# A change to a kernel

A Trainium2 kernel in raw Bass. Each change is traced through the code before it is run; then its result is given, and at the end why.

## The inputs

From the reference program:

~~~python
kernel_name = 'mk_metaformer_d4_conv_nchw256_r4_1cf09a'
~~~

The reference program's inputs, by name, type and shape:

~~~text
x: float32 [16, 64, 16, 16]
L0_conv_conv_up_w: float32 [32, 64, 3, 3]
L0_conv_conv_up_b: float32 [32]
L0_conv_centroids: float32 [32, 64]
L0_conv_upfc_w: float32 [64, 2048]
L0_conv_upfc_b: float32 [64]
L0_conv_t1_w: float32 [64, 128, 1, 1]
L0_conv_t1_b: float32 [64]
L0_conv_t2_w: float32 [64, 64, 1, 1]
L0_conv_t2_b: float32 [64]
L0_ffn_attention_mask: float32 [8, 1, 1, 1024]
L0_ffn_wr: float32 [64, 1]
L0_ffn_br: float32 [1]
L0_ffn_w1: float32 [64, 256]
L0_ffn_b1: float32 [256]
L0_ffn_w2: float32 [256, 64]
L0_ffn_b2: float32 [64]
L1_conv_w1: float32 [32, 64]
L1_conv_w2: float32 [64, 32]
L1_conv_w_enc: float32 [1, 64]
L1_conv_b_enc: float32 [1]
L1_ffn_gate_w: float32 [64, 16]
L1_ffn_gate_b: float32 [16]
L1_ffn_w1: float32 [16, 64, 128]
L1_ffn_w2: float32 [16, 64, 128]
L1_ffn_w3: float32 [16, 128, 64]
L2_conv_wq: float32 [128, 64]
L2_conv_wdw: float32 [64, 1, 3, 3]
L2_conv_wpw: float32 [256, 64]
L2_conv_wout: float32 [64, 128]
L2_conv_bout: float32 [64]
L2_ffn_Wr: float32 [64, 8]
L2_ffn_br: float32 [8]
L2_ffn_ln_g: float32 [8, 64]
L2_ffn_ln_b: float32 [8, 64]
L2_ffn_W1: float32 [8, 64, 256]
L2_ffn_b1: float32 [8, 256]
L2_ffn_W2: float32 [8, 256, 64]
L2_ffn_b2: float32 [8, 64]
L3_conv_w: float32 [64, 64, 3, 3]
L3_ffn_Wr: float32 [64, 8]
L3_ffn_br: float32 [8]
L3_ffn_W1: float32 [8, 64, 128]
L3_ffn_b1: float32 [8, 128]
L3_ffn_W2: float32 [8, 128, 64]
L3_ffn_b2: float32 [8, 64]
L3_ffn_gamma: float32 [64]
L3_ffn_beta: float32 [64]
~~~

## The kernel

This version passes the check below. Parts that the changes do not touch are left out, as marked.

~~~python
from contextlib import ExitStack, contextmanager
import concourse.bass as bass
from concourse import mybir
F32 = mybir.dt.float32
F32R = mybir.dt.float32r
I32 = mybir.dt.int32
ALU = mybir.AluOpType
ACT = mybir.ActivationFunctionType
X_AXIS = mybir.AxisListType.X
P = 128
B, C, H, W = 16, 64, 16, 16
PIX = H * W
TOK = B * PIX
NT = TOK // P
G = 4
TG = NT // G
BG = B // G
QG = BG // 2
CHUNK = 512
NCHUNK = TOK // CHUNK
PADW = W + 2
PADPIX = (H + 2) * PADW
# ... lines 23 to 30 left out
def build(nc, a, out):
    ctx = ExitStack()
    with ctx:
# ... lines 34 to 45 left out
        def sb(name, shape, dt=F32, region="all"):
            size = 4
            for d in shape[1:]:
                size *= d
            at = BASE[region] + used[region]
            used[region] += (size + 31) // 32 * 32
            assert used[region] <= SIZE[region], (name, region, used[region])
            place[name] = at
            return nc.alloc_sbuf_tensor_at(name, shape, dt, offset=at)
        def over(name, other, shape, dt=F32):
            return nc.alloc_sbuf_tensor_at(name, shape, dt, offset=place[other])
# ... lines 57 to 64 left out
        def signals(*counts):
            made = {}
            for total, names in counts:
                for name in names.split():
                    handle, base = free.pop(0) if free else (sem(name), 0)
                    made[name] = Signal(handle, base)
                    made[name].total = total
                    made[name].lead = 0
            return made
        def retire(made):
            free.extend((x.sem, x.base + x.total) for name, x in made.items() if name[0] != "x")
        ps = ctx.enter_context(nc.psum_tensor("ps", [P, 8, 512], F32))
        ident = sb("ident", [P, P])
# ... lines 78 to 81 left out
        X = sb("X", [P, NT, C])
        XIN = sb("XIN", [P, B // 2, PIX])
        U = sb("U", [P, NT, C])
        Y = XIN[:, :, :].rearrange("p q s -> p (q s)").rearrange("p (t c) -> p t c", c=C)
        tok_tmp = [sb(f"tok_tmp{i}", [P, TG, C]) for i in range(2)]
        tok_split = [sb(f"tok_split{i}", [P, TG, 2, C], F32R) for i in range(2)]
# ... lines 88 to 95 left out
        rstd = sb("rstd", [P, NT])
        nmean = sb("nmean", [P, NT])
        nmr = sb("nmr", [P, NT])
        n2 = sb("n2", [P, NT])
        n2b = sb("n2b", [P, NT])
# ... lines 101 to 106 stand in the diff
        logit = sb("logit", [P, TG, K0], region="early")
        logit_sub = sb("logit_sub", [P, TG, K0], region="early")
        logit_exp = sb("logit_exp", [P, TG, K0], region="early")
        assign = [sb(f"assign{i}", [P, TG, K0], region="early") for i in range(2)]
        R8 = [sb(f"R8_{i}", [P, TG]) for i in range(4)]
# ... lines 112 to 134 left out
        mlp_hid = [sb(f"mlp_hid{i}", [P, CHUNK], region="early") for i in range(2)]
        mlp_split = [sb(f"mlp_split{i}", [P, CHUNK], F32R, region="early") for i in range(2)]
# ... lines 137 to 187 left out
        out_sum = sb("out_sum", [P, 4, C], region="mid")
# ... lines 189 to 206 left out
        kv_in = [sb(f"kv_in{i}", [P, CHUNK], region="late") for i in range(2)]
# ... lines 208 to 227 left out
        w1_whole = over("w1_whole", "w1_6", [P, 2, E2, H2])
        w2_6 = sb("w2_6", [P, E2, 2, C], region="late")
        cw_buf = over("cw_buf", "disp_all", [C, 4, 9 * C])
        cw_raw, cw_q1, cq_lo, cq_hi = [cw_buf[:, i, :] for i in range(4)]
        cq_hi = cq_hi.bitcast(F32R)
        cw_q = sb("cw_q", [C, C * 9], region="mid")
        amax = [sb(f"amax{i}", [C, 1], region="mid") for i in range(4)]
# ... lines 235 to 242 stand in the diff
        bet = sb("bet", [P, C], region="last")
        w1_8raw = sb("w1_8raw", [P, E3, H3], region="last")
        w1_8 = sb("w1_8", [P, E3, 2, H3], F32R, region="last")
        w2_8 = sb("w2_8", [P, E3, C], region="last")
        b1_8 = sb("b1_8", [E3, H3], region="last")
# ... lines 248 to 250 left out
        im = [sb(f"im{i}", [B, E3], region="last") for i in range(8)]
        i1 = [sb(f"i1_{i}", [B, 1], region="last") for i in range(4)]
# ... lines 253 to 261 left out
        w1_pick = [sb(f"w1_pick{i}", [P, 2, H3], F32R, region="last") for i in range(8)]
        w2_pick = [sb(f"w2_pick{i}", [P, C], region="last") for i in range(8)]
        gelu_buf = [hid_buf[i // 2][:, (i % 2) * PIX:(i % 2 + 1) * PIX] for i in range(8)]
        sum_copy = [sb(f"sum_copy{i}", [P, PIX], region="last") for i in range(2)]
        class Chain:
            def __init__(self, eng, name):
                self.eng, self.sem, self.count, self.turn = eng, sem("chain_" + name), 0, None
            def link(self, ins):
# ... lines 270 to 273 left out
                else:
                    i, first, per = self.turn
                    self.eng.wait_ge(self.sem, i * per + (self.count - first * per))
            @contextmanager
            def loop(self, first, last, per):
                base = self.count
                with self.eng.Fori(first, last) as i:
                    self.turn = (i, first, per)
# ... lines 282 to 286 left out
        vlink, plink = vchain.link, pchain.link
# ... lines 288 to 293 left out
        def wdma(eng, key, dst, src):
# ... lines 295 to 297 left out
            with nc.allow_non_contiguous_dma(reason="small weights"):
                eng.dma_start(dst, src).then_inc(w_loaded[key][0], 16)
# ... lines 300 to 316 left out
        def consts_pool(pool):
# ... lines 318 to 323 left out
            for i in range(2):
                pool.memset(unit_tok[i][:, :, C:P], 1.0).then_inc(s["consts"], 1)
                pool.memset(padded_img[i][:, :, :].bitcast(F32), 0.0).then_inc(s["consts"], 1)
        NCONST = 7
        s_cu, s_t, s_fc = [[sem(f"w_{part}_{step}") for step in ("ps", "copied", "split")] for part in ("cu", "t", "fc")]
# ... lines 329 to 335 left out
        def xt_scalar(act):
            for g in range(G):
                act.wait_ge(s["xt_ps"], g + 1)
                act.activation(X[:, g * TG:(g + 1) * TG, :].rearrange("p t c -> p (t c)"), ps[:, 4 + g, :],
                               ACT.Copy).then_inc(s["xt_done"], 1)
# ... lines 341 to 357 left out
        def w0_scalar(act):
# ... lines 359 to 368 left out
            act.activation(centT[:, :], ps[0:C, 1, 3 * C:3 * C + K0], ACT.Copy).then_inc(s_t[1], 1)
        def fc_scalar(act):
            act.wait_ge(s_fc[0], 1)
            act.activation(fcT[:, :, :].rearrange("p j c -> p (j c)"), ps[:, 2:4, :].rearrange("p a b -> p (a b)"),
                           ACT.Copy).then_inc(s_fc[1], 1)
        def cu_vector(dve):
            dve.wait_ge(s_cu[1], 1)
            vlink(dve.tensor_copy(w_cu[:, :, 0, :], w_cu_t[:, :, :]))
            dve.tensor_tensor(w_cu[:, :, 1, :], w_cu_t[:, :, :], w_cu[:, :, 0, :].bitcast(F32), ALU.subtract).then_inc(s_cu[2], 1)
        def t_split_vector(dve):
# ... lines 379 to 384 left out
            dve.tensor_tensor(t2[:, 1, :], t2_t[:, :], t2[:, 0, :].bitcast(F32), ALU.subtract).then_inc(s_t[2], 1)
# ... lines 386 to 397 left out
        def ln_stats_of(dve, g, x_sem, var_sem, per=1):
            dve.wait_ge(*x_sem(per * (g + 1)))
            ln_stats(dve, g, X[:, g * TG:(g + 1) * TG, :], var_sem)
            dve.wait_ge(*var_sem(g + 1))
# ... lines 402 to 419 left out
        def ln_norm(act, g, rstd_sem, u_sem, src=X, dst=None, by_dve=TG // 2):
# ... lines 421 to 449 left out
        def chunk_norm(act, i, rstd_sem, u_sem, src=X, dst=U):
# ... lines 451 to 455 left out
        def chunk_splits(dve, u_sem, fs_sem, ps_sem, groups):
            for g in groups:
                dve.wait_ge(*u_sem(2 * g + 2))
                if g >= 2:
                    dve.wait_ge(*ps_sem(2 * (g - 1)))
                split(dve, tok_split[g % 2], U[:, g * TG:(g + 1) * TG, :], fs_sem)
        def ln_norm_vector(dve, g, rstd_sem, u_sem, src=X, dst=None, by_dve=TG // 2):
# ... lines 463 to 473 left out
        def split(dve, us, u, ready):
            vlink(dve.tensor_copy(us[:, :, 0, :], u))
            dve.tensor_tensor(us[:, :, 1, :], u, us[:, :, 0, :].bitcast(F32), ALU.subtract).then_inc(ready.sem, 1)
        def transpose_tiles(pe, us, banks, done):
            for t in range(TG):
                last = pe.transpose(ps[:, banks[t // 4], (t % 4) * P:(t % 4 + 1) * P],
                                    us[:, t, :, :].rearrange("p h c -> p (h c)").bitcast(F32), ident[:, :])
                if t % 4 == 3:
                    last.then_inc(done.sem, 1)
        def to_padded(act, bank, xp, qi, done, extra_wait=None):
            v = ps[:, bank, :].rearrange("p (h r y x) -> p h r y x", h=2, r=2, x=W)
            for half in range(2):
                dst = xp[:, 2 * qi:2 * qi + 2, :].rearrange("p r (y x) -> p r y x", x=PADW)
                last = act.activation(dst[:, :, 1 + half * 8:9 + half * 8, 1:1 + W], v[:, half, :, :, :], ACT.Copy)
            last.then_inc(done.sem, 1)
# ... lines 489 to 502 left out
        def c0_vector(dve):
# ... lines 504 to 509 left out
            def norm(g):
                sl = slice(g * TG, (g + 1) * TG)
                src = X[:, sl, :]
                xc, us, xs, xn = tok_tmp[g % 2], tok_split[g % 2], unit_split[g % 2], unit_tok[g % 2]
# ... lines 514 to 525 left out
            def soft(g):
# ... lines 527 to 531 left out
                dve.tensor_tensor(logit_sub[:, :, :], logit[:, :, :], bc(R8[0][:, :], K0), ALU.subtract).then_inc(m["c0_sub"].sem, 1)
# ... lines 533 to 548 left out
        def c0_scalar(act):
            act.wait_ge(s["consts"], NCONST)
            wwait(act, "b_cu")
            def move(g):
                for j in range(2):
                    act.wait_ge(*m["c0_ft_ps"](2 * g + j + 1))
                    act.activation(tokT[:, (2 * g + j) * 512:(2 * g + j + 1) * 512], ps[:, j, :], ACT.Copy).then_inc(m["c0_ft"].sem, 1)
                if g >= 2:
                    act.wait_ge(*m["c0_cv_ps"](2 * (g - 1)))
                for j in range(2):
                    act.wait_ge(*m["c0_xt_ps"](2 * g + j + 1))
                    to_padded(act, 2 + j, padded_img[g % 2], j, m["c0_xp"])
# ... lines 561 to 577 left out
        def c0_tensor(pe):
# ... lines 579 to 590 left out
            def conv(g):
                xp = padded_img[g % 2][:, :, :].rearrange("p b (y x) -> p b y x", x=PADW)
                for j in range(2):
                    pe.wait_ge(*m["c0_xp"](2 * g + j + 1))
                    if g == 0:
                        pe.wait_ge(s["xt_done"], G)
                        pe.wait_ge(s_cu[2], 1)
                    else:
                        pe.wait_ge(*m["c0_cv"](2 * (g - 1) + j + 1))
                    for t in range(9):
                        dy, dx = t // 3, t % 3
                        last = pe.matmul(ps[0:C, 4 + j, :], w_cu[:, t, :, :].rearrange("p h k -> p (h k)"),
                                         xp[:, 2 * j:2 * j + 2, dy:dy + H, dx:dx + W], start=(t == 0), stop=(t == 8))
                    last.then_inc(m["c0_cv_ps"].sem, 1)
            def logits_t(g):
                if g >= 1:
                    pe.wait_ge(*m["c0_sub"](g))
                for j in range(2):
                    pe.wait_ge(*m["c0_cv"](2 * g + j + 1))
                    for t in range(4):
                        half, r = t // 2, t % 2
                        c0 = r * PIX + half * P
# ... lines 613 to 632 left out
        def u_vector(dve):
            e0, e1, e2, e3 = [x[:, :, :] for x in clus]
# ... lines 635 to 639 left out
            dve.tensor_tensor(e2, e1, e1, ALU.mult).then_inc(m["u_sq"].sem, 1)
# ... lines 641 to 648 left out
            dve.tensor_reduce(clus_sum[0][:, :], e2, X_AXIS, ALU.add).then_inc(m["u_tot"].sem, 1)
# ... lines 650 to 712 left out
        def t_scalar(act):
            act.wait_ge(*m["u_vd"](1))
            for j in range(NCHUNK):
# ... lines 716 to 718 left out
                for r in range(2):
                    b = 2 * j + r
                    src = ps[:, 2 + j % 2, :].rearrange("p (h r s) -> p h r s", h=2, r=2)[:, :, r, :]
                    dst = mlp_hid[j % 2][:, :].rearrange("p (h r s) -> p h r s", h=2, r=2)[:, :, r, :]
                    last = act.activation(dst, src, ACT.Relu, bias=V[:, b:b + 1])
                last.then_inc(m["t_h"].sem, 1)
        def t_vector(dve):
            wwait(dve, "b_t2")
            def hs(j):
# ... lines 728 to 731 left out
                dve.tensor_tensor(mlp_split[j % 2][C:P, :], mlp_hid[j % 2][C:P, :], mlp_split[j % 2][C:P, :].bitcast(F32),
                                  ALU.subtract).then_inc(m["t_hs"].sem, 1)
# ... lines 734 to 765 left out
        def ln_vector(dve, rstd_sem, u_sem, fs_sem, ps_sem, extra=None, by_dve=TG // 2):
            for g in range(G):
# ... lines 768 to 771 left out
                split(dve, tok_split[g % 2], U[:, sl, :], fs_sem)
                if extra:
                    extra(g, sl)
        def ln_tensor(pe, fs_sem, ps_sem, ft_sem, first_wait=(), then=None):
            for g in range(G):
# ... lines 777 to 782 left out
                transpose_tiles(pe, tok_split[g % 2], (0, 1), ps_sem)
# ... lines 784 to 788 left out
        def ln_scalar(act, rstd_sem, u_sem, ps_sem, ft_sem, first_wait=(), sums=None, by_dve=TG // 2, then=None):
# ... lines 790 to 792 left out
            for g in range(G):
# ... lines 794 to 798 left out
                for j in (2 * g, 2 * g + 1):
                    act.wait_ge(*ps_sem(j + 1))
                    if sums is None:
                        act.activation(tokT[:, j * CHUNK:(j + 1) * CHUNK], ps[:, j % 2, :], ACT.Copy).then_inc(ft_sem.sem, 1)
                        continue
                    for r in range(2):
                        src, dst = [x.rearrange("p (h r s) -> p r h s", h=2, r=2)[:, r, :, :]
# ... lines 806 to 808 left out
        def f_pool(pool):
            ln_pool(pool, 1e-5, m["f_var"], m["f_rstd"])
            for g in range(G):
                sl = slice(g * TG, (g + 1) * TG)
                pool.wait_ge(*m["f_fs"](g + 1))
                pool.tensor_tensor(X[:, sl, :], X[:, sl, :], U[:, sl, :], ALU.add).then_inc(m["f_u"].sem, 1)
# ... lines 815 to 817 left out
        def f_vector(dve):
# ... lines 819 to 832 left out
            dve.tensor_scalar(tk[:, 0:PIX], tk[:, 0:PIX], -2.9e38, None, ALU.is_le).then_inc(m["f_mask"].sem, 1)
# ... lines 834 to 839 left out
            for g in range(G):
# ... lines 841 to 847 left out
                dve.tensor_tensor(X[:, sl, :], X[:, sl, :], Y[:, sl, :], ALU.add).then_inc(m["x2"].sem, 1)
# ... lines 849 to 851 left out
        def f_weights(dve):
            wwait(dve, "f1")
            vlink(dve.tensor_copy(f1[:, 0, :], f1_raw[:, :]))
            dve.tensor_tensor(f1[:, 1, :], f1_raw[:, :], f1[:, 0, :].bitcast(F32), ALU.subtract).then_inc(s_f1, 1)
        s_f1 = sem("f1_split")
        def f_scalar(act):
# ... lines 858 to 866 left out
            def move(j):
                act.wait_ge(*m["f_y_ps"](j + 1))
                if j >= 2:
                    act.wait_ge(*m["f_yt_ps"](j - 1))
                act.activation(ffn_outT[j % 2][:, :], ps[0:C, 4 + j % 2, :], ACT.Copy).then_inc(m["f_y"].sem, 1)
# ... lines 872 to 877 left out
        def f_tensor(pe):
# ... lines 879 to 903 left out
            def back(j):
                pe.wait_ge(*m["f_y"](j + 1))
                if j == 6:
                    pe.wait_ge(*m["f_yb"](1))
                for t in range(4):
                    o = (j % 2) * 4 + t
                    last = pe.transpose(ps[:, YB[j // 2], o * C:(o + 1) * C], ffn_outT[j % 2][:, t * P:(t + 1) * P], ident[0:C, 0:C])
                last.then_inc(m["f_yt_ps"].sem, 1)
# ... lines 912 to 1041 left out
        def router_logits(dve, mm, rts, half, ne, bias, bank, rescale=None):
# ... lines 1043 to 1052 left out
            dve.tensor_tensor(rt[1], rt[0], bc(r[0], ne), ALU.subtract).then_inc(mm["sub"].sem, 1)
        def router_top2(dve, mm, rts, half, ne, step):
# ... lines 1055 to 1057 left out
            if step == 0:
                dve.wait_ge(*mm["exp"](half + 1))
# ... lines 1060 to 1085 left out
        def router_scalar(act, mm, rts, half):
            act.wait_ge(*mm["sub"](half + 1))
            act.activation(rts[half][2], rts[half][1], ACT.Exp).then_inc(mm["exp"].sem, 1)
        def router_move(act, mm, half, bank):
            act.wait_ge(*mm["dt_ps"](half + 1))
            act.activation(disp_rows[:, half * 2 * P:(half + 1) * 2 * P], ps[:, bank, 0:2 * P], ACT.Copy).then_inc(mm["dt"].sem, 1)
        def router_store(sp, mm, ne, chunks, half, stored):
            rows, per = 4 * ne, P // (4 * ne)
            dram = disp_dram[0 if ne == E1 else 1]
            sp.wait_ge(*mm["dt"](half + 1))
            for j in chunks:
                at = j % per * rows
                sp.dma_start(dram[j].rearrange("e (t s) -> t e s", s=P),
                             disp_rows[at:at + rows, j // per * P:(j // per + 1) * P]).then_inc(stored, 16)
            sp.wait_ge(stored, 16 * (chunks[-1] + 1))
        def router_load(sp, mm, ne, i, landed):
            pairs = ne // 4
            dram = disp_dram[0 if ne == E1 else 1]
            for k in range(2):
                if i >= 1:
                    sp.wait_ge(*mm["w"](2 + (i - 1) * 2 * pairs + (k + 1) * pairs))
                for r in range(2):
                    src = dram[i, r * 2 * pairs + k * pairs:r * 2 * pairs + (k + 1) * pairs, :]
                    sp.dma_start(disp_all[r * C:(r + 1) * C, k, 0:pairs, :],
                                 src.unsqueeze(0).to_broadcast([C, pairs, CHUNK])).then_inc(landed[k], 16)
        def add_weighed(pool, mm, pairs, between):
            pool.sem_inc(mm["acc"].sem, 1)
            per = pairs - 1
            for i in range(NCHUNK):
                for p in range(1, pairs):
                    pool.wait_ge(*mm["w"](2 + i * pairs + p + 1))
                    if p >= 2:
                        pool.wait_ge(*mm["acc"](1 + i * per + p - 1))
                    pool.tensor_tensor(out_acc[:, :], out_acc[:, :], weighed[p % 2], ALU.add).then_inc(mm["acc"].sem, 1)
                    between(i, p)
        def weigh_wait(dve, mm, pairs, landed, i, p):
            per = pairs - 1
# ... lines 1123 to 1127 left out
            elif p <= 2:
                dve.wait_ge(*mm["acc"](i * per + 2 - p))
            else:
                dve.wait_ge(*mm["acc"](i * per + p - 1))
# ... lines 1132 to 1152 left out
        def e1_weights_vector(dve):
# ... lines 1154 to 1156 left out
            dve.tensor_tensor(gw2[:, 1, :], gw[:, :], gw2[:, 0, :].bitcast(F32), ALU.subtract).then_inc(s_gw, 1)
        def e1_weights_scalar(act, step):
# ... lines 1159 to 1161 left out
            act.activation(w12[:, 0, k, 4 * i:4 * i + 4, :], w12_raw[:, k, 4 * i:4 * i + 4, :], ACT.Copy).then_inc(s_w12h, 1)
        def e1_weights_pool(pool):
            for k in range(2):
                for i in range(4):
                    sl = slice(4 * i, 4 * i + 4)
                    pool.wait_ge(s_w12h, 4 * k + i + 1)
                    pool.tensor_tensor(w12[:, 1, k, sl, :], w12_raw[:, k, sl, :], w12[:, 0, k, sl, :].bitcast(F32),
                                       ALU.subtract).then_inc(s_w12, 1)
        def e1_pool(pool):
            ln_pool(pool, 1e-5, e1["var"], e1["rstd"])
            hmask_pool(pool)
            def between(i, p):
                if i == 0 or (i == 1 and p == 1):
                    e = (PAIRS1 - 1) * i + p - 1
                    pool.wait_ge(*prep["hi"](e + 1))
                    pool.tensor_tensor(w1_6[:, 1, e, :], w1_whole[:, 1, e, :], w1_6[:, 0, e, :].bitcast(F32),
                                       ALU.subtract).then_inc(prep["lo"].sem, 1)
# ... lines 1179 to 1182 left out
        def experts_sum(dve, mm, i):
            dve.wait_ge(*mm["t_ps"](i + 2))
            dve.tensor_reduce(out_sum[:, :, :], ps[:, 7, :].rearrange("p (t h c) -> p t c h", h=2, c=C), X_AXIS,
                              ALU.add).then_inc(mm["ta"].sem, 1)
        def experts_add(dve, mm, i):
            dve.wait_ge(*mm["ta"](i + 2))
            xs = X[:, bass.ts(i, 4), :]
            dve.tensor_tensor(xs, xs, out_sum[:, :, :], ALU.add).then_inc(mm["x"].sem, 1)
# ... lines 1191 to 1214 left out
        def prep_ln(act):
            act.wait_ge(*prep["filled"](1))
            act.activation(lng[:, :], ps[:, 4, AT_LNG:AT_LNG + E2], ACT.Copy)
            act.activation(lnb[:, :], ps[0:C, 4, AT_LNB:AT_LNB + E2], ACT.Copy).then_inc(prep["ln"].sem, 1)
# ... lines 1219 to 1240 left out
        def prep_scalar(act, e):
# ... lines 1242 to 1247 left out
            else:
                act.activation(w1_6[:, 0, f, :], w1_raw[:, f, :], ACT.Copy, scale=lng[:, f:f + 1]).then_inc(prep["hi"].sem, 1)
        def e1_vector(dve):
# ... lines 1251 to 1254 left out
            dve.sem_inc(mm["ta"].sem, 1)
# ... lines 1256 to 1324 left out
        def e1_tensor(pe):
# ... lines 1326 to 1367 left out
            def back(i):
                pe.wait_ge(*mm["acc"](1 + (i + 1) * (PAIRS1 - 1)))
                pe.wait_ge(*mm["ta"](i + 1))
                for t in range(4):
                    last = pe.transpose(ps[:, 7, t * P:(t + 1) * P], out_acc[:, t * P:(t + 1) * P], ident[:, :])
                last.then_inc(mm["t_ps"].sem, 1)
# ... lines 1374 to 1400 left out
        def quantise(dve, step):
            if step == 0:
                wwait(dve, "cw")
# ... lines 1404 to 1435 left out
        def d_vector(dve):
            dve.wait_ge(*m["d_hm"](3))
            def q_center(g):
# ... lines 1439 to 1443 left out
                for j in range(2):
                    dve.tensor_tensor(q_logit[:, 4 * j:4 * j + 4, :].rearrange("p t (h d) -> p (t h) d", d=DH),
                                      ps[:, 2 + j, :].rearrange("p (t d) -> p t d", d=DH),
                                      bc(qr[0][:, j * 32:(j + 1) * 32], DH), ALU.subtract).then_inc(m["d_ql"].sem, 1)
# ... lines 1448 to 1490 left out
        def e2_front(dve, g):
            ln_norm_vector(dve, g, e2["rstd"], e2["xu"])
            if g >= 2:
                dve.wait_ge(*e2["ft_ps"](2 * (g - 1)))
            split(dve, tok_split[g % 2], U[:, g * TG:(g + 1) * TG, :], e2["fs"])
        def d_scalar(act):
            def padded(g):
                if g >= 2:
                    act.wait_ge(*m["d_cv_ps"](2 * (g - 1)))
# ... lines 1500 to 1509 left out
            def q_move(g):
                for j in range(2):
                    act.wait_ge(*m["d_qt_ps"](2 * g + j + 1))
                    act.activation(q_T[:, (2 * g + j) * CHUNK:(2 * g + j + 1) * CHUNK], ps[:, j, :], ACT.Copy).then_inc(m["d_qt"].sem, 1)
            def kd(j):
                act.wait_ge(*m["d_cv_ps"](j + 1))
                if j >= 2:
                    act.wait_ge(*m["d_v_ps"](j - 1))
                act.activation(kv_in[j % 2][:, :], ps[:, 4, :], ACT.Copy).then_inc(m["d_kd"].sem, 1)
            def kexp(j):
# ... lines 1520 to 1522 left out
                act.activation(v_tok[j % 2][:, :, :].rearrange("p t c -> p (t c)"), ps[:, 6, :], ACT.Copy).then_inc(m["d_v"].sem, 1)
# ... lines 1524 to 1529 left out
            def kt(j):
                act.wait_ge(*m["d_kt_ps"](j + 1))
                act.activation(k_tok[j % 2][:, :, :].rearrange("p t c -> p (t c)"), ps[:, 7, :], ACT.Copy).then_inc(m["d_kt"].sem, 1)
# ... lines 1533 to 1554 left out
        def d_tensor(pe):
            pe.wait_ge(*e1["ta"](NCHUNK + 1))
# ... lines 1557 to 1572 left out
            def conv(j):
                g, jj = j // 2, j % 2
                xp = padded_img[g % 2][:, :, :].rearrange("p b (y x) -> p b y x", x=PADW)
                pe.wait_ge(*m["d_xp"](j + 1))
                if j >= 1:
                    pe.wait_ge(*m["d_kd"](j))
                for t in range(9):
                    dy, dx = t // 3, t % 3
                    last = pe.matmul(ps[:, 4, :], wdw[:, t, :, :].rearrange("p h c -> p (h c)"),
                                     xp[:, 2 * jj:2 * jj + 2, dy:dy + H, dx:dx + W], start=(t == 0), stop=(t == 8))
                last.then_inc(m["d_cv_ps"].sem, 1)
# ... lines 1584 to 1659 left out
        U2 = 2 * E2
        PAIRS2 = E2 // 2
        EXPERT2 = [t // 4 + PAIRS2 * (t % 4 // 2) for t in range(U2)]
        e2 = signals((G, "var rstd xu once fs"), (G, "lg_ps"), (1, "sub exp top dt_ps dt"), (NCHUNK, "ft_ps ft x"),
                     (4 + NCHUNK * U2, "act"), (NCHUNK * U2, "h_ps"), (2 + NCHUNK * PAIRS2, "o_ps w"),
                     (1 + NCHUNK * (PAIRS2 - 1), "acc"), (1 + NCHUNK, "t_ps ta"))
        e2["o_ps"].lead = 2
# ... lines 1667 to 1685 left out
            sp.wait_ge(*e1["x"](NCHUNK))
            wdma(sp, "e2w2", w2_6[:, :, :, :], a["L2_ffn_W2"].rearrange("e (h p) o -> p e h o", p=P))
        def e2_pool(pool):
            wwait(pool, "datt")
            for g in range(G):
                sl = slice(g * TG, (g + 1) * TG)
                pool.wait_ge(*m["d_u"](2 * g + 2))
                pool.tensor_tensor(X[:, sl, :], X[:, sl, :], bcm(b_o[:, :], TG), ALU.add).then_inc(m["d_xo"].sem, 1)
            for g in (0, 1):
                ln_twice_rstd(pool, g, 1e-5, e2["var"], e2["rstd"])
            ln_once_rstd(pool, 0, 1e-5, e2["once"])
            for g in (2, 3):
                ln_twice_rstd(pool, g, 1e-5, e2["var"], e2["rstd"])
            for g in (1, 2, 3):
                ln_once_rstd(pool, g, 1e-5, e2["once"])
            def between(i, p):
                if i == 0 and p == 1:
                    pool.wait_ge(*m["q_i8hi"](1))
                    pool.tensor_tensor(w1_8[:, :, 1, :], w1_8raw[:, :, :], w1_8[:, :, 0, :].bitcast(F32), ALU.subtract).then_inc(m["q_i8lo"].sem, 1)
                if i >= 1 and p == 1:
                    chunk_rstd(pool, i - 1, eps_c, m["q_var"], m["q_rstd"])
            add_weighed(pool, e2, PAIRS2, between)
            chunk_rstd(pool, NCHUNK - 1, eps_c, m["q_var"], m["q_rstd"])
        def taps_tensor(pe, u):
            wv = cw_q[:, :].rearrange("o (c t) -> o t c", t=9)
            if u == 1:
                pe.wait_ge(*m["d_cw"](1))
                for t in range(8):
                    last = pe.matmul(ps[0:C, 7, t * C:(t + 1) * C], wv[:, t, :], ident[0:C, 0:C], is_transpose=True)
                last.then_inc(m["q_wps"].sem, 1)
            if u == 9:
                pe.wait_ge(*m["q_tap"](1))
                pe.matmul(ps[0:C, 7, 0:C], wv[:, 8, :], ident[0:C, 0:C], is_transpose=True).then_inc(m["q_wps2"].sem, 1)
            if u == 15:
                pe.wait_ge(*m["q_w"](1))
        def taps_vector(dve, u):
            if u in (4, 6):
                h = (u - 4) // 2
                if h == 0:
                    dve.wait_ge(*m["q_wps"](1))
                last = dve.tensor_copy(cw_t[h * C:(h + 1) * C, 0:8, :], ps[0:C, 7, :].rearrange("p (t o) -> p t o", o=C))
                if h == 1:
                    last.then_inc(m["q_tap"].sem, 1)
# ... lines 1729 to 1739 stand in the diff
            dve.sem_inc(mm["ta"].sem, 1)
            def rescale(dve, r1, r2):
                dve.wait_ge(*mm["once"](G))
                vlink(dve.tensor_tensor(r8[6][:, :], vpe[:, :], rstd[:, :], ALU.mult))
                vlink(dve.tensor_tensor(r8[7][:, :], r8[6][:, :], rn[:, :], ALU.mult))
# ... lines 1745 to 1753 left out
            def chunk(i, prev):
                for p in range(PAIRS2):
# ... lines 1756 to 1760 left out
                    elif prev is not None:
# ... lines 1762 to 1764 left out
                    if p == 1:
                        experts_finish(dve, mm, prev)
                        for step in range(STEPS):
                            chunk_stats(dve, prev, X, m["q_var"], step)
            chunk(0, None)
# ... lines 1770 to 1776 stand in the diff
        def e2_scalar(act):
            mm = e2
            for g in range(G):
                for j in (2 * g, 2 * g + 1):
                    act.wait_ge(*mm["ft_ps"](j + 1))
                    act.activation(tokT[:, j * CHUNK:(j + 1) * CHUNK], ps[:, j % 2, :], ACT.Copy).then_inc(mm["ft"].sem, 1)
# ... lines 1783 to 1787 left out
            def chunk(i, prev):
                for u in range(U2):
                    act.wait_ge(*mm["h_ps"](i * U2 + (u + 1)))
# ... lines 1791 to 1795 left out
                    if u == 12 and prev is None:
                        wwait(act, "i8")
                        act.activation(w1_8[:, :, 0, :], w1_8raw[:, :, :], ACT.Copy).then_inc(m["q_i8hi"].sem, 1)
                    if u == 15 and prev is not None:
                        chunk_norm(act, prev, m["q_rstd"], m["q_u"])
# ... lines 1801 to 1803 left out
            chunk_norm(act, NCHUNK - 1, m["q_rstd"], m["q_u"])
        def e2_tensor(pe):
            mm = e2
            ln_tensor(pe, mm["fs"], mm["ft_ps"], mm["ft"], then=lambda g: router_tensor(pe, g, gw2_6, E2, 7, mm["lg_ps"]))
            def hidden(i, u):
                e, h = EXPERT2[u], u % 2
                pe.wait_ge(*mm["act"](i * U2 + (u + 1)))
                for part in range(2):
                    last = pe.matmul(ps[:, u % 4, :], w1_6[:, part, e, h * P:(h + 1) * P], tokT[:, bass.ts(i, CHUNK)],
# ... lines 1813 to 1817 left out
            def outp(i, p):
                pe.wait_ge(*mm["act"](i * U2 + (4 * p + 8)))
# ... lines 1820 to 1826 left out
            def chunk(i, prev):
                for p in range(PAIRS2):
# ... lines 1829 to 1836 left out
                    elif prev is not None:
# ... lines 1838 to 1840 left out
                    if p == 1 and prev is not None:
                        back(prev)
            def back(i):
                pe.wait_ge(*mm["acc"](1 + (i + 1) * (PAIRS2 - 1)))
                pe.wait_ge(*mm["ta"](i + 1))
                for t in range(4):
                    last = pe.transpose(ps[:, 7, t * P:(t + 1) * P], out_acc[:, t * P:(t + 1) * P], ident[:, :])
                last.then_inc(mm["t_ps"].sem, 1)
            chunk(0, None)
            for i in range(1, NCHUNK):
                chunk(i, i - 1)
# ... lines 1852 to 1929 stand in the diff
                       (1, "i_mean i_lg_ps i_l i_e i_rw i_ld_ps i_l2 i_e2 i_w i_we i_top i_tr_ps i_tr i_bc_ps i_ready"),
                       (4 + NU, "i_h"), (8 + NU, "i_y_ps"), (NU, "i_h_ps i_ws"), (2 + NCHUNK, "i_yc i_t_ps i_z"))
        m.update(sig8)
        CAP = -(-TOK * 5 // 4 // E3)
# ... lines 1934 to 1945 left out
        def i_pool(pool):
            ln_pool(pool, 1e-5, m["i_var"], m["i_rstd"])
            wwait(pool, "i8")
            for g in range(G):
                sl = slice(g * TG, (g + 1) * TG)
                pool.wait_ge(*m["i_fs"](g + 1))
                pool.tensor_tensor(X[:, sl, :], X[:, sl, :], bcm(bet[:, :], TG), ALU.add).then_inc(m["i_xb"].sem, 1)
            ln_pool(pool, 1e-5, m["z_var"], m["z_rstd"])
        HB, SUM, BACK = (2, 3, 4, 5), (6, 1), (7, 0)
        def i_vector(dve):
# ... lines 1956 to 1958 left out
            dve.tensor_scalar(mean8[:, :], tsum[:, :], 1.0 / PIX, None, ALU.mult).then_inc(m["i_mean"].sem, 1)
            dve.wait_ge(*m["i_lg_ps"](1))
            vlink(dve.tensor_tensor(im[0][:, :], ps[0:B, 3, 0:E3], br_8[:, :], ALU.add))
            vlink(dve.tensor_reduce(i1[0][:, :], im[0][:, :], X_AXIS, ALU.max))
            dve.tensor_scalar(im[1][:, :], im[0][:, :], i1[0][:, :], None, ALU.subtract).then_inc(m["i_l"].sem, 1)
            dve.wait_ge(*m["i_e"](1))
            vlink(dve.tensor_reduce(i1[0][:, :], im[2][:, :], X_AXIS, ALU.add))
# ... lines 1966 to 1968 left out
            vlink(dve.tensor_scalar(im[4][:, :], ps[0:B, 3, 0:E3], float(PIX), None, ALU.mult))
# ... lines 1970 to 1973 left out
            dve.tensor_scalar(im[1][:, :], im[0][:, :], i1[0][:, :], None, ALU.subtract).then_inc(m["i_l2"].sem, 1)
# ... lines 1975 to 1989 left out
            dve.tensor_tensor(i1[0][:, :], i1[3][:, :], i1[2][:, :], ALU.subtract).then_inc(m["i_w"].sem, 1)
# ... lines 1991 to 2010 left out
            dve.wait_ge(*m["q_i8lo"](1))
# ... lines 2012 to 2038 left out
            for g in range(G):
# ... lines 2040 to 2043 left out
                ln_norm_vector(dve, g, m["z_rstd"], m["z_u"], src=U, dst=tok_tmp[g % 2], by_dve=2)
                vlink(dve.tensor_tensor(xc, xc, bcm(gam[:, :], TG), ALU.mult))
                dve.wait_ge(*m["i_xb"](g + 1))
                dve.tensor_tensor(X[:, sl, :], X[:, sl, :], xc, ALU.add).then_inc(m["x8"].sem, 1)
        def i_scalar(act):
# ... lines 2049 to 2058 left out
            def gelu(two, p):
                for n in range(4):
# ... lines 2061 to 2063 left out
                    act.activation(gelu_buf[u], ps[:, HB[n], 0:PIX], ACT.Gelu,
                                   bias=b1u[:, n % 2, bass.ds(two * 4 + (2 * p + n // 2), 1)]).then_inc(m["i_h"].sem, 1)
            def move(two, p):
                act.wait_ge(*m["i_y_ps"](two * 8 + (4 * p + 12)))
                act.wait_ge(*m["i_t_ps"](two * 2 + (p + 1)))
                act.activation(sum_copy[p][:, :], ps[:, SUM[p], 0:PIX], ACT.Identity,
                               bias=b2u[:, bass.ds(two * 2 + p, 1)]).then_inc(m["i_yc"].sem, 1)
            def chunks(two, prev):
                for p in range(2):
                    gelu(two, p)
                    move(two, p)
            chunks(0, None)
            with act.Fori(1, NCHUNK // 2) as two:
                chunks(two, None)
            for g in range(G):
                if g >= 2:
# ... lines 2080 to 2086 stand in the diff
            pe.matmul(ps[0:B, 3, 0:E3], mean8[:, :], wr_8[:, :], start=True, stop=True).then_inc(m["i_lg_ps"].sem, 1)
            pe.wait_ge(*m["i_rw"](1))
            pe.matmul(ps[0:B, 3, 0:E3], ones[0:B, 0:B], im[3][:, :], start=True, stop=True).then_inc(m["i_ld_ps"].sem, 1)
            pe.wait_ge(*m["i_top"](1))
            for k in range(2):
# ... lines 2092 to 2105 left out
            def hidden(two, p):
                cols = tokT[:, bass.ts(two * 2 + p, CHUNK)].rearrange("p (h r s) -> p r h s", h=2, r=2)
                for n in range(4):
# ... lines 2109 to 2111 left out
                    for part in range(2):
                        last = pe.matmul(ps[:, HB[n], 0:PIX], w1_pick[u][:, part, :], cols[:, n // 2, :, :],
                                         start=(part == 0), stop=(part == 1))
                    last.then_inc(m["i_h_ps"].sem, 1)
            def outp(two, p):
                pe.wait_ge(*m["i_yc"](two * 2 + (p + 1)))
                pe.wait_ge(*m["i_h"](two * 8 + (4 * p + 8)))
                for k in range(2):
                    for r in range(2):
                        u = 4 * p + 2 * r + k
                        pe.matmul(ps[r * C:(r + 1) * C, SUM[p], 0:PIX], w2_pick[u][:, :], gelu_buf[u], start=(k == 0),
                                  stop=(k == 1)).then_inc(m["i_y_ps"].sem, 1)
            def back(two, p):
                pe.wait_ge(*m["i_yc"](two * 2 + (p + 3)))
                pe.wait_ge(*m["i_z"](two * 2 + (p + 1)))
                for h in range(2):
                    last = pe.transpose(ps[:, BACK[p], h * P:(h + 1) * P], sum_copy[p][:, h * P:(h + 1) * P], ident[:, :])
                last.then_inc(m["i_t_ps"].sem, 1)
# ... lines 2130 to 2152 left out
        def o_scalar(act):
            for g in range(G):
                act.wait_ge(s_ot, g + 1)
                act.activation(OUTB[:, 2 * g:2 * g + 2, :].rearrange("p q s -> p (q s)"), ps[:, g % 2, :], ACT.Copy).then_inc(s_oc, 1)
# ... lines 2157 to 2247 left out
~~~

## The check

Each version is built for the chip and then run in the instruction-level simulator with its race detector on. The run must end, and the outputs must be finite and agree with the reference within bounds. A version can fail by a data race, a semaphore race, a deadlock, NaN or inf, wrong values, a read of memory that it has not written, or a refusal by the build. The simulator fills memory that was never written with NaN and refuses most reads of bytes that still belong to an earlier tile.

## Change 1, to the kernel above

~~~diff
--- before.py
+++ after.py
@@ -101,6 +101,7 @@
         n2c = sb("n2c", [P, NT])
         rn = sb("rn", [P, NT])
         padded_img = [sb(f"padded_img{i}", [P, BG, PADPIX], F32R) for i in range(2)]
+        padded_pair = [over(f"padded_pair{i}", f"padded_img{i}", [P, 2, PADPIX]) for i in range(2)]
         unit_tok = [sb(f"unit_tok{i}", [P, TG, P], region="early") for i in range(2)]
         unit_split = [sb(f"unit_split{i}", [P, TG, 2, C], F32R, region="early") for i in range(2)]
         convT = [sb(f"convT{i}", [C, CHUNK], region="early") for i in range(2)]
@@ -235,8 +236,7 @@
         sc_hi = sb("sc_hi", [C, 1], F32R, region="mid")
         nsc = [sb(f"nsc{i}", [C, 1], region="mid") for i in range(2)]
         cw_t = sb("cw_t", [P, 9, C], region="last")
-        cw = sb("cw", [P, 9, 2, C], F32R, region="last")
-        conv_copy = [sb(f"conv_copy{i}", [P, CHUNK], region="last") for i in range(2)]
+        conv_copy = [sb(f"conv_copy{i}", [P, 2, PIX], region="last") for i in range(2)]
         wr_8 = sb("wr_8", [P, E3], region="last")
         br_8 = sb("br_8", [B, E3], region="last")
         gam = sb("gam", [P, C], region="last")
@@ -1729,11 +1729,7 @@
             if u == 11:
                 dve.wait_ge(*m["q_wps2"](1))
                 dve.tensor_copy(cw_t[0:C, 8, :], ps[0:C, 7, 0:C])
-                vlink(dve.tensor_copy(cw_t[C:P, 8, :], ps[0:C, 7, 0:C]))
-            if u == 12:
-                vlink(dve.tensor_copy(cw[:, :, 0, :], cw_t[:, :, :]))
-            if u == 13:
-                dve.tensor_tensor(cw[:, :, 1, :], cw_t[:, :, :], cw[:, :, 0, :].bitcast(F32), ALU.subtract).then_inc(m["q_w"].sem, 1)
+                dve.tensor_copy(cw_t[C:P, 8, :], ps[0:C, 7, 0:C]).then_inc(m["q_w"].sem, 1)
         def e2_vector(dve):
             mm = e2
             dve.sem_inc(mm["w"].sem, 2)
@@ -1770,7 +1766,6 @@
             with vchain.loop(1, NCHUNK, 3) as i:
                 chunk(i, i - 1)
             weigh(NCHUNK - 1, PAIRS2 - 1)
-            chunk_splits(dve, m["q_u"], m["q_fs"], m["q_ft_ps"], (0, 1))
             experts_finish(dve, mm, NCHUNK - 1)
             for step in range(STEPS):
                 chunk_stats(dve, NCHUNK - 1, X, m["q_var"], step)
@@ -1852,78 +1847,81 @@
             outp(NCHUNK - 1, PAIRS2 - 1)
             back(NCHUNK - 1)
         retire(sig5)
-        sig7 = signals((G, "q_fs"), (NCHUNK, "q_var q_rstd q_u q_ft_ps q_xp q_cv_ps q_cv q_t_ps q_ta x7"),
+        sig7 = signals((G, "q_ft_ps q_xp q_cv_ps q_cv q_t_ps x7"), (NCHUNK, "q_var q_rstd q_u"),
                        (1, "q_wps q_tap q_wps2 q_w q_i8hi q_i8lo"))
         m.update(sig7)
         def q_sync(sp):
             wdma(sp, "cw", cw_raw, a["L3_conv_w"].rearrange("o c h w -> o (c h w)"))
         def q_vector(dve):
-            chunk_splits(dve, m["q_u"], m["q_fs"], m["q_ft_ps"], (2, 3))
-            for j in range(NCHUNK):
-                sl = slice(4 * j, 4 * j + 4)
-                dve.wait_ge(*m["q_t_ps"](j + 1))
-                dve.tensor_reduce(out_sum[:, :, :], ps[:, 4 + j % 2, :].rearrange("p (t h c) -> p t c h", h=2, c=C), X_AXIS,
-                                  ALU.add).then_inc(m["q_ta"].sem, 1)
-                dve.wait_ge(*m["q_ta"](j + 1))
-                dve.tensor_tensor(X[:, sl, :], X[:, sl, :], out_sum[:, :, :], ALU.add).then_inc(m["x7"].sem, 1)
-                dve.wait_ge(*m["x7"](j + 1))
-                if j % 2 == 1:
-                    ln_stats_of(dve, j // 2, m["x7"], m["i_var"], per=2)
+            for g in range(G):
+                xs = X[:, g * TG:(g + 1) * TG, :]
+                dve.wait_ge(*m["q_t_ps"](g + 1))
+                dve.tensor_tensor(xs, xs, ps[:, 6 + g % 2, :].rearrange("p (t c) -> p t c", c=C), ALU.add).then_inc(m["x7"].sem, 1)
+                ln_stats_of(dve, g, m["x7"], m["i_var"])
         def q_scalar(act):
             def padded(g):
+                act.wait_ge(*m["q_ft_ps"](g + 1))
                 if g >= 2:
-                    act.wait_ge(*m["q_cv_ps"](2 * (g - 1)))
-                for j in range(2):
-                    act.wait_ge(*m["q_ft_ps"](2 * g + j + 1))
-                    to_padded(act, j, padded_img[g % 2], j, m["q_xp"])
-            def move(j):
-                act.wait_ge(*m["q_cv_ps"](j + 1))
-                if j >= 2:
-                    act.wait_ge(*m["q_t_ps"](j - 1))
-                act.activation(conv_copy[j % 2][:, :], ps[:, 2 + j % 2, :], ACT.Copy).then_inc(m["q_cv"].sem, 1)
+                    act.wait_ge(*m["q_cv_ps"](g - 1))
+                dst = padded_pair[g % 2][:, :, :].rearrange("p q (y x) -> p q y x", x=PADW)
+                act.activation(dst[:, :, 1:1 + H, 1:1 + W], ps[:, g % 2, :].rearrange("p (q y x) -> p q y x", q=2, x=W),
+                               ACT.Copy).then_inc(m["q_xp"].sem, 1)
+            def move(g):
+                act.wait_ge(*m["q_cv_ps"](g + 1))
+                if g >= 2:
+                    act.wait_ge(*m["q_t_ps"](g - 1))
+                for r in range(2):
+                    last = act.activation(conv_copy[g % 2][:, r, :], ps[:, 2 + 2 * (g % 2) + r, 0:PIX], ACT.Copy)
+                last.then_inc(m["q_cv"].sem, 1)
             padded(0)
             for g in range(G):
                 if g + 1 < G:
                     padded(g + 1)
-                move(2 * g)
-                move(2 * g + 1)
+                move(g)
         def q_tensor(pe):
             pe.wait_ge(*m["q_w"](1))
             def tr(g):
-                pe.wait_ge(*m["q_fs"](g + 1))
-                if g >= 1:
-                    pe.wait_ge(*m["q_xp"](2 * g))
-                transpose_tiles(pe, tok_split[g % 2], (0, 1), m["q_ft_ps"])
-            def conv(j):
-                g, jj = j // 2, j % 2
-                xp = padded_img[g % 2][:, :, :].rearrange("p b (y x) -> p b y x", x=PADW)
-                pe.wait_ge(*m["q_xp"](j + 1))
-                if j >= 2:
-                    pe.wait_ge(*m["q_cv"](j - 1))
+                pe.wait_ge(*m["q_u"](2 * g + 2))
+                if g >= 2:
+                    pe.wait_ge(*m["q_xp"](g - 1))
+                elif g == 0:
+                    pe.wait_ge(*e2["act"](4 + NCHUNK * U2))
+                for i in range(4):
+                    t = g * TG + 2 * i
+                    last = pe.transpose(ps[:, g % 2, i * P:(i + 1) * P], U[:, t:t + 2, :].rearrange("p t c -> p (t c)"), ident[:, :])
+                last.then_inc(m["q_ft_ps"].sem, 1)
+            def conv(g):
+                xp = padded_pair[g % 2][:, :, :].rearrange("p q (y x) -> p q y x", x=PADW)
+                pe.wait_ge(*m["q_xp"](g + 1))
+                if g >= 2:
+                    pe.wait_ge(*m["q_cv"](g - 1))
+                elif g == 1:
+                    pe.wait_ge(*e2["ta"](1 + NCHUNK))
                 for t in range(9):
                     dy, dx = t // 3, t % 3
-                    last = pe.matmul(ps[:, 2 + jj, :], cw[:, t, :, :].rearrange("p h c -> p (h c)"),
-                                     xp[:, 2 * jj:2 * jj + 2, dy:dy + H, dx:dx + W], start=(t == 0), stop=(t == 8))
+                    for r in range(2):
+                        for q in range(2):
+                            rows, cols = slice(r * C, (r + 1) * C), slice(q * C, (q + 1) * C)
+                            last = pe.matmul(ps[cols, 2 + 2 * (g % 2) + r, 0:PIX], cw_t[rows, t, :],
+                                             xp[rows, q, dy:dy + H, dx:dx + W], start=(t == 0), stop=(t == 8))
                 last.then_inc(m["q_cv_ps"].sem, 1)
-            def back(j):
-                pe.wait_ge(*m["q_cv"](j + 1))
-                if j >= 2:
-                    pe.wait_ge(*m["q_ta"](j - 1))
-                for t in range(4):
-                    half, r = t // 2, t % 2
-                    c0 = r * PIX + half * P
-                    last = pe.transpose(ps[:, 4 + j % 2, t * P:(t + 1) * P], conv_copy[j % 2][:, c0:c0 + P], ident[:, :])
+            def back(g):
+                pe.wait_ge(*m["q_cv"](g + 1))
+                if g >= 2:
+                    pe.wait_ge(*m["x7"](g - 1))
+                for r in range(2):
+                    for h in range(2):
+                        dst = ps[:, 6 + g % 2, :].rearrange("p (q h r c) -> p h r q c", q=2, h=2, r=2)[:, h, r, :, :]
+                        last = pe.matmul(dst, conv_copy[g % 2][:, r, h * P:(h + 1) * P], ident[:, :], is_transpose=True)
                 last.then_inc(m["q_t_ps"].sem, 1)
             tr(0)
             for g in range(G):
                 if g + 1 < G:
                     tr(g + 1)
-                conv(2 * g)
+                conv(g)
                 if g:
-                    back(2 * g - 1)
-                conv(2 * g + 1)
-                back(2 * g)
-            back(NCHUNK - 1)
+                    back(g - 1)
+            back(G - 1)
         retire(e2)
         NU = 2 * B
         sig8 = signals((G, "i_var i_rstd i_fs i_u i_xb z_var z_rstd z_u x8"), (NCHUNK, "i_ft_ps i_ft"),
@@ -2080,7 +2078,7 @@
                     act.wait_ge(*m["x8"](g - 1))
                 ln_norm(act, g, m["z_rstd"], m["z_u"], src=U, dst=tok_tmp[g % 2], by_dve=2)
         def i_tensor(pe):
-            pe.wait_ge(*m["x7"](NCHUNK))
+            pe.wait_ge(*m["x7"](G))
             ln_tensor(pe, m["i_fs"], m["i_ft_ps"], m["i_ft"])
             pe.wait_ge(*m["i_mean"](1))
             wwait(pe, "i8")
~~~

### Trace

1. Hunks in order.
 - Line 101: adds `padded_pair`, an F32 [P, 2, PADPIX] view over each `padded_img`.
 - Line 235: drops `cw` from region "last" and reshapes `conv_copy` to [P, 2, PIX].
 - `taps_vector`: drops u 12 and 13, and `q_w` now rides on the second tap-8 copy.
 - `e2_vector`: drops `chunk_splits` for groups 0 and 1.
 - sig7: six signals go to G, `q_fs` and `q_ta` are dropped.
 - `q_vector`, `q_scalar`, `q_tensor`: rewritten per group with banks 0-1 (transposes), 2-5 (conv), 6-7 (back).
 - `i_tensor`: `x7(NCHUNK)` becomes `x7(G)`.

2. Does `padded_pair` have zero borders? `consts_pool` memsets all of `padded_img[i]`, 4 images of 18*18 words. The overlay covers images 0 and 1 with the same PADPIX pitch, so borders coincide. The printed `to_padded` writes `1:1+W` and rows 1-16 only. The new ACT write covers every interior element, `1:1+H, 1:1+W`, so nothing old is read. F32 operands on both sides of the conv ask for no float32r rounding.

3. Space and layout. `conv_copy` keeps 2048 bytes per partition. Region "last" loses 9*2*64*4 = 4608 bytes, so later buffers move down by that much. Which dead buffers "last" overlays is in left-out lines (23-45). The printed lines show no conflict, and the shift stays inside the region.

4. Geometry of the transpose. TG = 32/4 = 8. `to_padded` reads four tiles as (h r), so tile 4q+2h+r is half h of image r of pair q. `tr` takes tiles t, t+1 with t = 8g+2i: rows 0-63 are r=0, rows 64-127 are r=1, and i = 2q+h. Column i*128 is q*256 + h*128, which is exactly the `(q y x)` view that ACT reads. The images land where the conv expects them.

5. Conv operands. `cw_t[rows, t, :]` is [64, 64] with c on partitions and o on the free axis, filled in both halves by the u 4, 6 and 11 copies. `xp[rows, q, ...]` is [64, 16, 16] on the same start partition, 0 or 64. Output is partitions q*64, 256 columns. The Trainium skill's TensorE page derives the tile position from those start partitions, and 0/64 are legal. Without `cw`, plain fp32 products replace the hi/lo sums, so the `h` reduction goes too. The result is the same quantity.

6. Do the interleaved groups collide? r selects bank 2+2*(g%2)+r, so the two row tiles never share a bank. q=0 and q=1 share a bank but occupy quadrants 0-1 and 2-3. The PSUM page says a first matmul clears bits per bank and written quadrants, so each `start=(t == 0)` clears only its own group. Row tiles in separate banks also satisfy the warning on that page.

7. Back. `conv_copy[:, r, h*128...]` is [(q c), 128 pixels]. Its transpose goes to columns q*256+h*128+r*64+c, i.e. tile 4q+2h+r, matching `X[:, g*TG:...]` viewed as (t c). The four transposes fill all 512 columns, disjointly. The `[P, 2, 64]` output has 128 elements against 128 identity columns. `is_transpose=True` with F32 throughout is the form that `taps_tensor` also issues. DVE adds one SBUF and one PSUM operand, which is legal.

8. Is `q_w` raised too early? At u=11 the copies to rows 0-63 and 64-127 run on DVE, and the second increments. DVE is strict FIFO by the PSUM page, so both the cw_t writes and the bank 7 reads precede it. The u 4/6 copies are covered by `q_tap`, which PE waits on at u=9. PE still waits `q_w(1)` at u=15 before `back` reuses bank 7.

9. Handover of banks from e2. Bank 0: `tr(0)` waits `e2["act"](4 + NCHUNK * U2)`, the full total, so ACT has finished with hidden banks 0-3. Bank 1 and conv(0)'s banks 2-3 follow in PE order. Banks 4-5: conv(1) waits `e2["ta"](1 + NCHUNK)` = 9, one `sem_inc` plus eight sums. The last sum follows `weigh(NCHUNK - 1, PAIRS2 - 1)` on DVE, so the expert outputs have been read. back(0) on 6 and back(1) on 7 come after conv(1) on PE, hence after that wait too.

10. Can conv_copy overlay something e2 still reads? `move(0)` follows conv(0), which follows e2's `back(7)` on PE, and that waits the full `acc` total, so the weighing is over.

11. Run of the loops. PE: tr0, tr1, conv0, tr2, conv1, back0, tr3, conv2, back1, conv3, back2, back3. ACT: padded0, padded1, move0, padded2, move1, padded3, move2, move3.
 - tr2 wants `q_xp(1)` and `q_u(6)`; padded2 wants `q_ft_ps(3)` and `q_cv_ps(1)`, both earlier on PE.
 - conv2 wants `q_xp(3)` and `q_cv(1)`; move2 wants `q_cv_ps(3)` and `q_t_ps(1)`.
 - back2 wants `q_cv(3)` and `x7(1)`; back3 wants `q_cv(4)` and `x7(2)`.
 No cycle. Each two-slot buffer is guarded by the consumer of g-2.

12. Does removing `chunk_splits` strand a wait? It consumed `q_u` and fed `q_fs`; both uses are gone. `q_u` still counts 8 from `chunk_norm`, the last at the end of `e2_scalar`, ahead of `q_scalar`. Its `q_var` comes from DVE after `experts_finish(7)`, which needs only e2's `back(7)`. tr3's `q_u(8)` is met.

13. U is now read by PE directly. Group g of U is rewritten in the i phase only after statistics behind `x7(g+1)`, and that descends from tr(g) through ft, xp, cv and back. X of group g is written after `chunk_norm` read it, by the same chain. `tok_split` has no q reader left.

14. Counts: ft_ps, xp, cv_ps, cv, t_ps and x7 are each incremented four times, equal to G. `ln_stats_of` with per=1 waits `x7(g+1)`. `retire(e2)` stands after q, so sig7 does not share e2's handles. sig8 may take them, but its first increments follow x7(1), after both new e2 waits. The free-list order shifts, and the left-out retirements cannot be traced.

15. Weighing: no fault was found. The riskiest new access is conv(1) writing banks 4 and 5 that the experts used; `pe.wait_ge(*e2["ta"](1 + NCHUNK))` closes it. Residual doubt is the shifted "last" region and the semaphore reuse. The forecast is a pass.

Verdict before the run: it passes the check (chance of passing: 83 in 100).

### Result

The version read memory that it had not written, or went out of bounds.

~~~text
RuntimeError: Attempt to read data for sbuf tensor padded_pair0_78 (id: 35) accessed memory that's potentially conflicting with
  - padded_img0_76 (line 54, 
~~~

## Trying a fix

The message names the tensor being read, `padded_pair0_78` (id 35), and the one it conflicts with, `padded_img0_76`, allocated by the return of `sb` at line 54. `consts_pool` zeroes the border through `padded_img`. `padded(g)` writes only `1:1+H, 1:1+W` through `padded_pair`. At t = 0, `conv(0)` reads row 0 and column 0, so those bytes still belong to `padded_img0`: equal addresses and zero contents do not give the second tensor ownership. The added `over` line set this off, for both buffers. The repair must keep the zeros and the fp32 reads in one tensor. A bitcast slice of `padded_img` does so and cures `padded_pair1` too; another memset through the overlay would only move ownership. The reshaped `conv_copy` is fully written before its reads.

~~~diff
--- before.py
+++ after.py
@@ -102,5 +102,5 @@
         rn = sb("rn", [P, NT])
         padded_img = [sb(f"padded_img{i}", [P, BG, PADPIX], F32R) for i in range(2)]
-        padded_pair = [over(f"padded_pair{i}", f"padded_img{i}", [P, 2, PADPIX]) for i in range(2)]
+        padded_pair = [x[:, 0:2, :].bitcast(F32) for x in padded_img]
         unit_tok = [sb(f"unit_tok{i}", [P, TG, P], region="early") for i in range(2)]
         unit_split = [sb(f"unit_split{i}", [P, TG, 2, C], F32R, region="early") for i in range(2)]
~~~

Border and interior are now written and read through one tensor, `padded_img`, so the ownership conflict should disappear for both buffers. The slice keeps shape [P, 2, PADPIX], and the bitcast keeps both matmul operands fp32. No count or byte total changes. Remaining risk lies in slicing the bitcast view again and in faults hidden behind the first: the shifted "last" region, the reordered semaphore list and the tiled convolution. These leave moderate doubt, with a pass more likely. Chance of passing: 84 in 100.

The patched version was refused by the build.

~~~text
DOES NOT COMPILE: [INTERNAL_ERROR] [NCC_INLA001] Unhandled exception with message: === BIR verification failed ===
Reason: Instruction output is consumed by FP32r matmult I-5325 but is not rounded to FP32r
Instruction: I-2233
Opcode: Activation
Instruction Source: (Activation: I-2233)Source Kernel "kernel:"File "kernel.py",line 1867
Output index: 0
Argument AP:
Access Pattern: [[1296,128],[324,2],[18,16],[1,16]]
Offset: 19
Memory Location: {padded_img0_76}@SB<0,73408>(128x5184)#Internal DebugInfo: <padded_img0_76||[128, 4, 324]>
[cut]
~~~

### A second try, on top of the first

The simulator was not reached, so the run does not test the ownership cause; the patch fell short of the build. Output 0 of activation I-2233, line 1867, goes to `padded_img0_76`: pitch 324, two images, 16 by 16, offset 19 = 18 + 1. That is the fp32 interior write of `padded(g)`. FP32r matmult I-5325 is matched with it by memory location; likely it is an earlier convolution reading `padded_img`. Declaring the output F32R would round the pixels, which no longer have a low half. The separate fp32 overlay therefore returns; that version passed the build. Its border needs zeros written through itself. Pool supplies them after `q_i8hi(1)`, which ACT raises behind `h_ps`, behind all earlier PE convolutions. A new signal orders ACT's interior write after both memsets.

~~~diff
--- before.py
+++ after.py
@@ -102,5 +102,5 @@
         rn = sb("rn", [P, NT])
         padded_img = [sb(f"padded_img{i}", [P, BG, PADPIX], F32R) for i in range(2)]
-        padded_pair = [x[:, 0:2, :].bitcast(F32) for x in padded_img]
+        padded_pair = [over(f"padded_pair{i}", f"padded_img{i}", [P, 2, PADPIX]) for i in range(2)]
         unit_tok = [sb(f"unit_tok{i}", [P, TG, P], region="early") for i in range(2)]
         unit_split = [sb(f"unit_split{i}", [P, TG, 2, C], F32R, region="early") for i in range(2)]
@@ -1702,4 +1702,6 @@
                 if i == 0 and p == 1:
                     pool.wait_ge(*m["q_i8hi"](1))
+                    for x in padded_pair:
+                        pool.memset(x[:, :, :], 0.0).then_inc(m["q_pz"].sem, 1)
                     pool.tensor_tensor(w1_8[:, :, 1, :], w1_8raw[:, :, :], w1_8[:, :, 0, :].bitcast(F32), ALU.subtract).then_inc(m["q_i8lo"].sem, 1)
                 if i >= 1 and p == 1:
@@ -1849,5 +1851,5 @@
         retire(sig5)
         sig7 = signals((G, "q_ft_ps q_xp q_cv_ps q_cv q_t_ps x7"), (NCHUNK, "q_var q_rstd q_u"),
-                       (1, "q_wps q_tap q_wps2 q_w q_i8hi q_i8lo"))
+                       (1, "q_wps q_tap q_wps2 q_w q_i8hi q_i8lo"), (2, "q_pz"))
         m.update(sig7)
         def q_sync(sp):
@@ -1860,4 +1862,5 @@
                 ln_stats_of(dve, g, m["x7"], m["i_var"])
         def q_scalar(act):
+            act.wait_ge(*m["q_pz"](2))
             def padded(g):
                 act.wait_ge(*m["q_ft_ps"](g + 1))
~~~

The fp32 writes leave the F32R location, and every word that the convolution reads is first written through `padded_pair`. Two increments match total 2, and Pool's wait depends on nothing in the q phase, so no cycle arises. The list now takes 16 handles, against 17 before the change, which moves the later handles by one. The shifted "last" region, semaphore reuse and tiled matmuls have still not been shown clean by a completed run; a pass remains likelier. Chance of passing: 82 in 100.

The patched version passed the check.

The run confirms that whole memsets through `padded_pair`, ordered before ACT's interior writes, cure the fault for the check; the patched version was not run on a chip. It keeps the whole change and adds two Pool memsets and one more signal. The claim that Pool's memsets come behind all earlier PE convolutions also rests on the order in which the engines call the `d_` and `e2_` functions, which stands in left-out lines. The first try's "another memset through the overlay would only move ownership" is false as an objection: that move is what passed. Taking I-5325 for an earlier convolution remains a likely reading.

## Why change 1 failed

The rule is the check's: the simulator refuses most reads of bytes that still belong to an earlier tile, and `over(...)` makes a separate tensor at the same offset. Before the change, the memset, `to_padded` and the convolution all used `padded_img`, so halo and interior had one owner.

The first patch met a second rule, this one of the build, as the message puts it for an activation: an output that an FP32r matmul consumes must be rounded to FP32r. By the refusal, an fp32 activation into the memory location of `padded_img` counts as such an output. The former `to_padded` wrote an F32R tensor; the separate fp32 overlay keeps the unrounded pixels out of that location.

Chip: the same bytes already hold zeros by the printed lines, because both views have the same pitch and the earlier convolutions use the same zero halo. By the same reading, the memsets of the last patch write zeros over zeros in the halo, so that patch only quiets the check. The writes of `padded` in `d_scalar` are partly left out.

On a chip. Only the checker objects to this; by the code and the pages no harm to the result on a chip follows (not run).

The trace in hindsight. Step 2 went wrong. It asked "Does `padded_pair` have zero borders?" and answered "so borders coincide", which settles the values but not under which name they were written. Its close, "so nothing old is read", is false: the convolution reads the border too, which only `padded_img` had written. It assumed that a memset through `padded_img` serves a read through `padded_pair`. The check states the refusal, and `over` visibly allocates a new tensor.

To carry over. When a change reads a buffer through a new overlay tensor, list which elements are written under the new name and compare them with every element read, halo included. Correct bytes left under the old name do not satisfy this checker on most reads. If a view of the old tensor is used instead, check also that its writes suit the dtype in which that tensor's other matmuls read it.
